# A change to a kernel

A Trainium2 kernel in Tile for eight cores. Each change is traced through the code before it is run; then its result is given, and at the end why.

## The inputs

From the reference program:

~~~python
kernel_name = 'mk_seq_preln_d1_jaxref_r8_d16aee'
_drawn_inputs = setup_float32
def setup_float32(seed: int=0):
    np.random.seed(seed)
    _w = jnp.asarray
    def _L0_attn_setup():
        import jax, jax.numpy as jnp
        import numpy as np
        LN_EPS = 1e-05
        def _phi(x):
            return jax.nn.elu(x) + 1.0
        key = jax.random.key(0)
        ks = jax.random.split(key, 5)
        B, N, D = (4, 1024, 128)
        s = 1.0 / np.sqrt(D)
        return {'H': jax.random.normal(ks[0], (B, N, D), dtype=jnp.float32), 'W_qkv': jax.random.normal(ks[1], (3 * D, D), dtype=jnp.float32) * s, 'b_qkv': jax.random.normal(ks[2], (3 * D,), dtype=jnp.float32) * 0.01, 'W_proj': jax.random.normal(ks[3], (D, D), dtype=jnp.float32) * s, 'b_proj': jax.random.normal(ks[4], (D,), dtype=jnp.float32) * 0.01, 'gamma': jnp.ones((D,), dtype=jnp.float32), 'beta': jnp.zeros((D,), dtype=jnp.float32)}
    _L0_attn_in = _L0_attn_setup()
    def _L0_ffn_setup():
        import jax, jax.numpy as jnp
        import numpy as np
        D_MODEL = 128
        HIDDEN = 512
        N_EXPERTS = 8
        TOP_K = 2
        key = jax.random.key(0)
        k_x, k_r, k_w1, k_w2 = jax.random.split(key, 4)
        x = jax.random.normal(k_x, (2, 128, D_MODEL), dtype=jnp.float32)
        Wr = jax.random.normal(k_r, (D_MODEL, N_EXPERTS), dtype=jnp.float32) * 0.02
        W1 = jax.random.normal(k_w1, (N_EXPERTS, D_MODEL, HIDDEN), dtype=jnp.float32) * 0.02
        W2 = jax.random.normal(k_w2, (N_EXPERTS, HIDDEN, D_MODEL), dtype=jnp.float32) * 0.02
        return {'x': x, 'Wr': Wr, 'W1': W1, 'W2': W2}
    _L0_ffn_in = _L0_ffn_setup()
    _d = {'L0_attn_H': _L0_attn_in['H'], 'L0_attn_W_qkv': _L0_attn_in['W_qkv'], 'L0_attn_b_qkv': _L0_attn_in['b_qkv'], 'L0_attn_W_proj': _L0_attn_in['W_proj'], 'L0_attn_b_proj': _L0_attn_in['b_proj'], 'L0_attn_gamma': _L0_attn_in['gamma'], 'L0_attn_beta': _L0_attn_in['beta'], 'L0_ffn_Wr': _L0_ffn_in['Wr'], 'L0_ffn_W1': _L0_ffn_in['W1'], 'L0_ffn_W2': _L0_ffn_in['W2']}
    _x0 = _d['L0_attn_H']
    _d['L0_attn_H'] = jax.random.normal(jax.random.fold_in(jax.random.key(0), 1), (16, 256, 128), dtype=_x0.dtype)
    del _x0
    return _d
def setup_float32(seed=0):
    import zlib
    import numpy as np
    out = dict(_drawn_inputs(seed))
    spreads = {'L0_attn_gamma': (1.0, 0.2), 'L0_attn_beta': (0.0, 0.1)}
    factors = {'L0_ffn_Wr': 4.756, 'L0_ffn_W1': 4.547, 'L0_ffn_W2': 4.492}
    for name, (base, spread) in spreads.items():
        noise = np.random.default_rng([zlib.crc32(name.encode()), seed]).standard_normal(out[name].shape)
        drawn = base * np.exp(spread * noise) if base else spread * noise
        out[name] = jnp.asarray(drawn.astype(out[name].dtype))
    for name, factor in factors.items():
        out[name] = (out[name] * factor).astype(out[name].dtype)
    return out
def setup_inputs():
    return {k: jnp.asarray(v).astype(jnp.bfloat16) for k, v in setup_float32(0).items()}
~~~

## The kernel

This version passes the check below.

~~~python
import numpy as np
import ml_dtypes
import concourse.tile as tile
import concourse.bass as bass
from concourse import mybir
from concourse.libnrt import PhysicalAddress, get_dma_mask_from_physical, logical_to_physical_core_id
BF = mybir.dt.bfloat16
F32 = mybir.dt.float32
F16 = mybir.dt.float16
I32 = mybir.dt.int32
ALU = mybir.AluOpType
ACT = mybir.ActivationFunctionType
AX = mybir.AxisListType
ET = mybir.EngineType
GROUP = [list(range(8))]
NS = 960
BIG = 12582912.0
def input_shard_spec():
    return {"L0_attn_H": (("core_a", "core_b", "hbm"), None, None)}
def _consts():
    p = np.arange(128)
    ident = np.eye(128)
    cen = ident - 1.0 / 128
    ltri = p[:, None] < p[None, :]
    h_row = p // 8
    h_col = (p // 8 % 4) * 4 + p // 32
    m = h_row[:, None] == h_col[None]
    e = np.arange(8)
    ehx = np.tile(np.concatenate([np.tile(e / 2.0, 4), -0.25 * np.ones(8)])[None], (128, 1))
    cb = np.concatenate([ident, cen, m, ltri, ehx], 1).astype(ml_dtypes.bfloat16)
    sel = np.zeros((128, 2, 2, 128))
    for t2 in range(2):
        for q in range(128):
            sel[q, t2, q % 2, q // 64 * 64 + t2 * 32 + q % 64 // 2] = 1
    sel = sel.reshape(128, 512).astype(ml_dtypes.bfloat16)
    mha = (p // 8 % 4)[:, None] == np.arange(4)[None]
    slot = p[:, None] + 128 * np.arange(8)[None]
    k = np.arange(7)
    row = np.concatenate([
        64 + 64 * e,
        [0], np.full(8, -BIG - 1),
        (k[:, None] + 6 - e[None]).ravel(),
    ])
    cf = np.concatenate([mha, slot, np.tile(row[None], (128, 1))], 1).astype(np.float32)
    return cb, sel, cf
def kernel(tc, ins, outs):
    nc = tc.nc
    H, Wqkv, bqkv = ins["L0_attn_H"], ins["L0_attn_W_qkv"], ins["L0_attn_b_qkv"]
    Wp, bp = ins["L0_attn_W_proj"], ins["L0_attn_b_proj"]
    gamma, beta = ins["L0_attn_gamma"], ins["L0_attn_beta"]
    Wr, W1, W2 = ins["L0_ffn_Wr"], ins["L0_ffn_W1"], ins["L0_ffn_W2"]
    out = outs[0]
    V, S, G, PE = nc.vector, nc.scalar, nc.gpsimd, nc.tensor
    cb_np, sel_np, cf_np = _consts()
    cbd = nc.inline_tensor(cb_np, name="cbd")
    seld = nc.inline_tensor(sel_np, name="seld")
    cfd = nc.inline_tensor(cf_np, name="cfd")
    with (
        tc.sbuf_pool(name="sb", bufs=1) as sb,
        tc.manual_schedule(engines={ET.PE, ET.SP, ET.Activation, ET.DVE, ET.Pool}),
    ):
        def T(shape, dt, name):
            return sb.tile(shape, dt, name=name)
        S.preload_act_table_set("natural_log_exp_and_others")
        h_sb = T([128, 4, 128], BF, "h_sb")
        for b in range(2):
            nc.sync.dma_start(out=h_sb[b * 64:(b + 1) * 64], in_=H[b].rearrange("(t r) d -> r t d", t=4))
        cb = T([128, 552], BF, "cb")
        nc.sync.dma_start(out=cb[:], in_=cbd[:, :])
        wq_sb = T([128, 3, 128], BF, "wq_sb")
        nc.sync.dma_start(out=wq_sb[:], in_=Wqkv[:, :].rearrange("(s p) c -> p s c", p=128))
        wp_sb = T([128, 128], BF, "wp_sb")
        nc.sync.dma_start(out=wp_sb[:], in_=Wp[:, :])
        wr_sb = T([128, 8], BF, "wr_sb")
        nc.sync.dma_start(out=wr_sb[:], in_=Wr[:, :])
        ga_c = T([128, 1], BF, "ga_c")
        nc.sync.dma_start(out=ga_c[:], in_=gamma[:, None])
        cf = T([128, 85], F32, "cf")
        nc.sync.dma_start(out=cf[:], in_=cfd[:, :])
        be_b = T([128, 128], BF, "be_b")
        nc.sync.dma_start(out=be_b[:], in_=beta[None, :].to_broadcast([128, 128]))
        bp_c = T([128, 1], BF, "bp_c")
        nc.sync.dma_start(out=bp_c[:], in_=bp[:, None])
        be_c = T([128, 1], BF, "be_c")
        nc.sync.dma_start(out=be_c[:], in_=beta[:, None])
        wall = T([128, 2, 8, 512], BF, "wall")
        wo = T([128, 7, 2, 512], BF, "wo")
        sel = T([128, 2, 2, 128], BF, "sel")
        for e in range(8):
            nc.sync.dma_start(out=wall[:, 0, e], in_=W1[e])
        nc.sync.dma_start(out=sel[:], in_=seld[:, :].rearrange("p (a b c) -> p a b c", a=2, b=2))
        for e in range(8):
            nc.sync.dma_start(out=wall[:, 1, e].rearrange("p (c d) -> p c d", c=4), in_=W2[e].rearrange("(c p) d -> p c d", p=128))
        bqz = T([128, 384], BF, "bqz")
        V.memset(bqz[:], 0.0)
        zw = T([128, 512], BF, "zw")
        V.memset(zw[:], 0.0)
        V.memset(bqz[0:2, 0:256], 1.0)
        onesq = T([128, 128], BF, "onesq")
        V.memset(onesq[:], 1.0)
        ones16 = T([128, 128], F16, "ones16")
        V.memset(ones16[:], 1.0)
        vx = T([128, 4, 132], BF, "vx")
        V.memset(vx[:, :, 128:132], 1.0)
        lg = T([128, 4, 9], F32, "lg")
        V.memset(lg[:], -3e38)
        rst = T([128, 4, 9], F32, "rst")
        V.memset(rst[:], 0.0)
        V.memset(rst[:, :, 0:1], -3e38)
        eps = T([128, 1], F32, "eps")
        V.memset(eps[:], 1e-5)
        mone = T([128, 1], F32, "mone")
        V.memset(mone[:], -1.0)
        mo = T([128, 9], F32, "mo")
        V.memset(mo[:], 7.0)
        xg = T([128, 1024], BF, "xg")
        ysl = T([128, 8, 128], BF, "ysl")
        V.memset(ysl[64:128, 7], 0.0)
        every = [T([128, 8, 256], BF, f"every{a}") for a in range(2)]
        G.dma_start(out=bqz[0:1, 256:384].rearrange("o (hb ha v) -> o hb ha v", hb=4, ha=4),
                    in_=bqkv[256:384].rearrange("(ha hb v) -> hb ha v", hb=4, ha=4)[None])
        G.dma_start(out=bqz[0:1, 0:256], in_=bqkv[None, 0:256])
        ioi = T([128, NS], I32, "ioi")
        G.iota(ioi[:], pattern=[[1, NS]], base=0, channel_multiplier=0)
        iof = T([128, NS], F16, "iof")
        G.tensor_copy(iof[:], ioi[:])
        ident, cen, mask, ltri, ehx = cb[:, 0:128], cb[:, 128:256], cb[:, 256:384], cb[:, 384:512], cb[:, 512:552]
        mha, slot = cf[:, 0:4], cf[:, 4:12]
        thr8, soff, k56 = cf[:, 12:20], cf[:, 20:29], cf[:, 29:85].rearrange("p (k e) -> p k e", k=7)
        with tc.psum_pool(name="ps", bufs=1) as ps:
            def warm(n, cols=256):
                wm = ps.tile([128, 512], F32, name=f"wm{nc.next_id()}", tag="b1")
                for _ in range(n):
                    PE.matmul(wm[:, 0:cols], lhsT=zw[:, 0:128], rhs=zw[:, 0:cols], start=True, stop=True)
            warm(13)
            HT_ps = ps.tile([128, 512], BF, name="HT_ps", tag="b2")
            for t in range(4):
                PE.transpose(HT_ps[:, t * 128:(t + 1) * 128], h_sb[:, t], ident)
            wT_ps = ps.tile([128, 384], BF, name="wT_ps", tag="b0")
            for s in range(3):
                PE.transpose(wT_ps[:, s * 128:(s + 1) * 128], wq_sb[:, s], ident)
            k_ps = [ps.tile([128, 2, 128], F32, name=f"k_ps{i}", tag=f"b{6 + i}") for i in range(2)]
            for i in range(2):
                PE.matmul(k_ps[i][:], lhsT=onesq[:], rhs=bqz[:, 128:256].unsqueeze(1).to_broadcast([128, 2, 128]), start=True, stop=False)
            wc_ps = ps.tile([128, 8], F32, name="wc_ps", tag="b3")
            PE.matmul(wc_ps[:], lhsT=cen, rhs=wr_sb[:], start=True, stop=True)
            st1 = T([128, 4, 6], F32, "st1")
            mv1 = T([128, 4, 2], F32, "mv1")
            r1 = T([128, 4], F32, "r1")
            xn = T([128, 4, 128], BF, "xn")
            for i in range(2):
                sl = slice(2 * i, 2 * i + 2)
                for t in (2 * i, 2 * i + 1):
                    V.bn_stats(st1[:, t], h_sb[:, t])
                for t in (2 * i, 2 * i + 1):
                    V.bn_aggr(mv1[:, t], st1[:, t])
                S.activation(r1[:, sl], mv1[:, sl, 1], ACT.Ln, bias=eps[:])
                S.activation(r1[:, sl], r1[:, sl], ACT.Exp, scale=-0.5)
            HT = T([128, 512], BF, "HT")
            for t in range(4):
                V.tensor_scalar(xn[:, t], h_sb[:, t], mv1[:, t, 0:1], r1[:, t:t + 1], op0=ALU.subtract, op1=ALU.mult)
            wT = T([128, 384], BF, "wT")
            S.copy(wT[:, 0:256], wT_ps[:, 0:256])
            S.copy(
                wT[:, 256:384].rearrange("p (hb ha v) -> p ha hb v", hb=4, ha=4),
                wT_ps[:, 256:384].rearrange("p (ha hb v) -> p ha hb v", hb=4, ha=4),
            )
            wrc = T([128, 8], F32, "wrc")
            S.copy(wrc[:], wc_ps[:])
            wpz = T([128, 4, 128], BF, "wpz")
            wpv = wp_sb[:].rearrange("e (it ig i2 v) -> e it i2 ig v", it=2, ig=4, i2=2)
            for k in range(4):
                G.tensor_copy(wpz[:, k].rearrange("p (a b c) -> p a b c", a=4, b=4), wpv[:, k // 2, k % 2].unsqueeze(2).to_broadcast([128, 4, 4, 8]))
            gaf = T([128, 1], F32, "gaf")
            G.tensor_copy(gaf[:], ga_c[:])
            gm9 = T([128, 9], F32, "gm9")
            G.tensor_scalar(gm9[:, 8:9], gaf[:], 1.0 / 128, None, op0=ALU.mult)
            G.tensor_scalar(gm9[:, 0:8], wrc[:], gaf[:], None, op0=ALU.mult)
            gmb = T([128, 137], BF, "gmb")
            G.tensor_copy(gmb[:, 128:137], gm9[:])
            gml = T([128, 9], BF, "gml")
            G.tensor_tensor(gml[:], gm9[:], gmb[:, 128:137], op=ALU.subtract)
            wrh = T([128, 8], BF, "wrh")
            G.tensor_copy(wrh[:], wrc[:])
            wrl = T([128, 8], BF, "wrl")
            G.tensor_tensor(wrl[:], wrc[:], wrh[:], op=ALU.subtract)
            q1 = T([128, 4], F32, "q1")
            G.tensor_scalar(q1[:], r1[:], 1.0, None, op0=ALU.add)
            xT_ps = [ps.tile([128, 256], BF, name=f"xT_ps{i}", tag=f"b{5 - i}") for i in range(2)]
            xT = T([128, 512], BF, "xT")
            wz1_ps = ps.tile([128, 4, 128], F32, name="wz1_ps", tag="b0")
            wzb = T([128, 2, 4, 128], BF, "wzb")
            for t in range(2):
                PE.transpose(xT_ps[0][:, t * 128:(t + 1) * 128], xn[:, t], ident)
            S.copy(xT[:, 0:256], xT_ps[0][:])
            for k in range(4):
                PE.matmul(wz1_ps[:, k], lhsT=wpz[:, k], rhs=cen, start=True, stop=True)
            for t in range(2):
                PE.transpose(xT_ps[1][:, t * 128:(t + 1) * 128], xn[:, 2 + t], ident)
            V.tensor_copy(xT[:, 256:512], xT_ps[1][:])
            V.tensor_copy(HT[:], HT_ps[:])
            S.copy(wzb[:, 0], wz1_ps[:])
            V.tensor_scalar(gmb[:, 0:128], cen, gaf[:], None, op0=ALU.mult)
            ek = T([128, 4, 128], BF, "ek")
            kk = T([128, 4, 128], BF, "kk")
            v_ps = ps.tile([128, 4, 128], F32, name="v_ps", tag="b3")
            PE.matmul(v_ps[:], lhsT=onesq[:], rhs=bqz[:, 256:384].unsqueeze(1).to_broadcast([128, 4, 128]), start=True, stop=False)
            for t in range(4):
                PE.matmul(k_ps[t // 2][:, t % 2], lhsT=xT[:, t * 128:(t + 1) * 128], rhs=wT[:, 128:256], start=False, stop=t % 2 == 1)
            for t in range(4):
                PE.matmul(v_ps[:, t], lhsT=xT[:, t * 128:(t + 1) * 128], rhs=wT[:, 256:384], start=False, stop=t == 3)
            q_ps = ps.tile([128, 512], F32, name="q_ps", tag="b0")
            PE.matmul(q_ps[:], lhsT=bqz[:, 0:128], rhs=onesq[:].unsqueeze(1).to_broadcast([128, 4, 128]), start=True, stop=False)
            xv = xT[:].rearrange("p (t b r i) -> p b i t r", t=4, b=2, r=4)
            for b in range(2):
                PE.matmul(q_ps[:, b * 256:(b + 1) * 256], lhsT=wT[:, 0:128], rhs=xv[:, b], start=False, stop=b == 1)
            R_ps = ps.tile([128, 137], F32, name="R_ps", tag="b2")
            PE.matmul(R_ps[:], lhsT=cen, rhs=gmb[:], start=True, stop=False)
            PE.matmul(R_ps[:, 128:137], lhsT=cen, rhs=gml[:], start=False, stop=True)
            Rb = T([128, 137], BF, "Rb")
            Rl = T([128, 9], BF, "Rl")
            for i in range(2):
                sl = slice(2 * i, 2 * i + 2)
                S.activation(ek[:, sl], k_ps[i][:], ACT.Exp, bias=mone[:])
                V.scalar_tensor_tensor(kk[:, sl], k_ps[i][:], 1.0, ek[:, sl], op0=ALU.max, op1=ALU.min)
            eqq = T([128, 512], BF, "eqq")
            S.activation(eqq[:], q_ps[:], ACT.Exp, bias=mone[:])
            S.copy(vx[:, :, 0:128], v_ps[:])
            S.copy(Rb[:], R_ps[:])
            g_ps = [ps.tile([128, 132], F32, name=f"g_ps{b}", tag=f"b{5 - b}") for b in range(2)]
            k1_ps = [ps.tile([128, 1], F32, name=f"k1_ps{b}", tag=f"b{6 + b}") for b in range(2)]
            warm(2)
            for t in range(4):
                for b in range(2):
                    PE.matmul(k1_ps[b][:], lhsT=kk[b * 64:(b + 1) * 64, t], rhs=vx[b * 64:(b + 1) * 64, t, 128:129], start=t == 0, stop=t == 3)
            warm(4)
            bsum = T([128, 1], F32, "bsum")
            V.tensor_reduce(bsum[:], be_b[:], axis=AX.X, op=ALU.add)
            wz1 = T([128, 4, 4, 128], BF, "wz1")
            wz2 = T([128, 4, 4, 128], BF, "wz2")
            wz3 = T([128, 4, 2, 4, 9], BF, "wz3")
            def masked(eng, dst, src, ha):
                eng.tensor_scalar(dst[:, ha], src, mha[:, ha:ha + 1], None, op0=ALU.mult)
            masked(V, wz1, wzb[:, 0], 0)
            kden = T([128, 2, 128], BF, "kden")
            kvbd = T([128, 2, 128], BF, "kvbd")
            for b in range(2):
                V.tensor_scalar(kden[:, b], mask, k1_ps[b][:], None, op0=ALU.mult)
            qT = T([128, 512], BF, "qT")
            V.scalar_tensor_tensor(qT[:], q_ps[:], 1.0, eqq[:], op0=ALU.max, op1=ALU.min)
            for t in range(4):
                for b in range(2):
                    PE.matmul(g_ps[b][:, 0:128], lhsT=kk[b * 64:(b + 1) * 64, t], rhs=vx[b * 64:(b + 1) * 64, t, 0:128], start=t == 0, stop=t == 3)
            for b in range(2):
                V.tensor_tensor(kvbd[:, b], g_ps[b][:, 0:128], mask, op=ALU.mult)
            V.tensor_tensor(Rl[:], R_ps[:, 128:137], Rb[:, 128:137], op=ALU.subtract)
            D_ps = ps.tile([128, 2, 2, 2, 4, 16], F32, name="D_ps", tag="b6")
            U_ps = ps.tile([128, 2, 2, 2, 4, 16], F32, name="U_ps", tag="b7")
            qv = qT[:].rearrange("p (b it ig i2 j) -> p b ig it i2 j", b=2, it=2, ig=4, i2=2)
            def heads(dst, w_):
                for b in range(2):
                    for hb in range(4):
                        for ig in range(4):
                            PE.matmul(dst[ig * 32:ig * 32 + 32, :, :, b, hb, :], lhsT=w_[:, b, hb * 32:hb * 32 + 32], rhs=qv[:, b, ig],
                                      start=True, stop=True)
            heads(D_ps, kden)
            heads(U_ps, kvbd)
            mix = ps.tile([128, 76], F32, name="mix", tag="b1")
            wz3_ps, lb_ps = mix[:, 0:36].rearrange("p (k c) -> p k c", k=4), mix[:, 36:76].rearrange("p (k c) -> p k c", k=5)
            for k in range(4):
                PE.matmul(wz3_ps[:, k], lhsT=wpz[:, k], rhs=Rb[:, 128:137], start=True, stop=False)
                PE.matmul(wz3_ps[:, k], lhsT=wpz[:, k], rhs=Rl[:], start=False, stop=True)
            for t in range(4):
                for n, r in enumerate((wrh, wrl)):
                    PE.matmul(lb_ps[:, t], lhsT=HT[:, t * 128:(t + 1) * 128], rhs=r[:], start=n == 0, stop=n == 1)
            for n, r in enumerate((wrh, wrl)):
                PE.matmul(lb_ps[:, 4], lhsT=be_c[:].to_broadcast([128, 128]), rhs=r[:], start=n == 0, stop=n == 1)
            wz2_ps = ps.tile([128, 4, 128], F32, name="wz2_ps", tag="b2")
            for k in range(4):
                PE.matmul(wz2_ps[:, k], lhsT=wpz[:, k], rhs=Rb[:, 0:128], start=True, stop=True)
            rinv = T([128, 2, 256], F32, "rinv")
            oT = T([128, 4, 128], BF, "oT")
            Dh = D_ps[:].rearrange("p it i2 b hb j -> p it (i2 b hb j)")
            Uh = U_ps[:].rearrange("p it i2 b hb j -> p it (i2 b hb j)")
            for it in range(2):
                S.activation(rinv[:, it], Dh[:, it], ACT.Ln)
            for it in range(2):
                S.activation(rinv[:, it], rinv[:, it], ACT.Exp, scale=-1.0)
            S.copy(wzb[:, 1], wz2_ps[:])
            masked(V, wz1, wzb[:, 0], 1)
            masked(V, wz1, wzb[:, 0], 2)
            lgb = T([128, 4, 8], F32, "lgb")
            V.tensor_tensor(lgb[:], lb_ps[:, 0:4], q1[:].unsqueeze(2).to_broadcast([128, 4, 8]), op=ALU.mult)
            masked(V, wz1, wzb[:, 0], 3)
            V.tensor_tensor(lgb[:], lgb[:], lb_ps[:, 4].unsqueeze(1).to_broadcast([128, 4, 8]), op=ALU.add)
            wz3b = T([128, 2, 4, 9], BF, "wz3b")
            V.tensor_copy(wz3b[:, 0], wz3_ps)
            for it in range(2):
                V.scalar_tensor_tensor(oT[:, 2 * it:2 * it + 2].rearrange("p a b -> p (a b)"), rinv[:, it], 1e6, Uh[:, it], op0=ALU.min, op1=ALU.mult)
                if it == 0:
                    V.tensor_tensor(wz3b[:, 1], wz3_ps, wz3b[:, 0], op=ALU.subtract)
            for ha in range(4):
                masked(V, wz3, wz3b[:], ha)
            for ha in (2, 3):
                S.activation(wz2[:, ha], wzb[:, 1], ACT.Copy, scale=mha[:, ha:ha + 1])
            base = T([128, 4, 128], F32, "base")
            for t in range(4):
                G.tensor_scalar(base[:, t], h_sb[:, t], mv1[:, t, 0:1], q1[:, t:t + 1], op0=ALU.subtract, op1=ALU.mult)
            bmean = T([128, 1], F32, "bmean")
            G.tensor_scalar(bmean[:], bsum[:], 1.0 / 128, None, op0=ALU.mult)
            bcen = T([128, 128], F32, "bcen")
            G.tensor_scalar(bcen[:], be_b[:], bmean[:], None, op0=ALU.subtract)
            G.tensor_tensor(base[:], base[:], bcen[:].unsqueeze(1).to_broadcast([128, 4, 128]), op=ALU.add)
            mub = T([128, 4], F32, "mub")
            G.tensor_scalar(mub[:], mv1[:, :, 0], bmean[:], None, op0=ALU.add)
            P1 = [ps.tile([128, 2, 128], F32, name=f"P1{i}", tag=f"b{4 * i}") for i in range(2)]
            P3 = ps.tile([128, 4, 9], F32, name="P3", tag="b3")
            P2 = [ps.tile([128, 2, 128], F32, name=f"P2{i}", tag=f"b{(2, 5)[i]}") for i in range(2)]
            bpl = bp_c[:].to_broadcast([128, 128])
            for dst, r, n in ((P1[0], cen, 2), (P1[1], cen, 2), (P2[0], Rb[:, 0:128], 2), (P2[1], Rb[:, 0:128], 2)):
                PE.matmul(dst[:], lhsT=bpl, rhs=r.unsqueeze(1).to_broadcast([128, n, 128]), start=True, stop=False)
            for n, r in enumerate((Rb[:, 128:137], Rl[:])):
                PE.matmul(P3[:], lhsT=bpl, rhs=r.unsqueeze(1).to_broadcast([128, 4, 9]), start=n == 0, stop=False)
            for ks, hs in (((0, 1), (2, 3, 0, 1)), ((2, 3), (2, 3)), ((2, 3), (0, 1))):
                for k in ks:
                    for ha in hs:
                        PE.matmul(P1[ha // 2][:, ha % 2], lhsT=oT[:, k], rhs=wz1[:, ha, k], start=False, stop=k == 3 and ha % 2 == 1)
            for ha in (2, 3):
                for k in range(4):
                    PE.matmul(P2[1][:, ha % 2], lhsT=oT[:, k], rhs=wz2[:, ha, k], start=False, stop=k == 3 and ha % 2 == 1)
            for hl in range(2):
                for k in range(4):
                    for ha in range(4):
                        PE.matmul(P3[:, ha], lhsT=oT[:, k], rhs=wz3[:, ha, hl, k], start=False, stop=hl == 1 and k == 3 and ha == 3)
            ss2 = T([128, 4], F32, "ss2")
            st2 = T([128, 2, 6], F32, "st2")
            mv2 = T([128, 2, 2], F32, "mv2")
            junk = T([128, 4, 128], BF, "junk")
            for t in range(2):
                S.activation(junk[:, t], P1[0][:, t], ACT.Square, accum_out=ss2[:, t:t + 1])
            for t in range(2):
                V.bn_stats(st2[:, t], P1[1][:, t])
            for t in range(2):
                V.bn_aggr(mv2[:, t], st2[:, t])
            for ha in (0, 1):
                masked(V, wz2, wzb[:, 1], ha)
            for ha in (0, 1):
                for k in range(4):
                    PE.matmul(P2[0][:, ha % 2], lhsT=oT[:, k], rhs=wz2[:, ha, k], start=False, stop=k == 3 and ha % 2 == 1)
            r2 = T([128, 4], F32, "r2")
            S.activation(r2[:, 0:2], ss2[:, 0:2], ACT.Ln, bias=eps[:], scale=1.0 / 128)
            S.activation(r2[:, 2:4], mv2[:, :, 1], ACT.Ln, bias=eps[:])
            S.activation(r2[:], r2[:], ACT.Exp, scale=-0.5)
            lgv = lg[:, :, 1:9]
            V.tensor_tensor(lgv, P3[:, :, 0:8], r2[:].unsqueeze(2).to_broadcast([128, 4, 8]), op=ALU.mult)
            V.tensor_tensor(lgv, lgv, lgb[:], op=ALU.add)
            seen = T([128, 4, 9], F32, "seen")
            V.tensor_tensor_scan(seen[:].rearrange("p a b -> p (a b)"), rst[:].rearrange("p a b -> p (a b)"), lg[:].rearrange("p a b -> p (a b)"), 0.0, op0=ALU.add, op1=ALU.max)
            m1 = seen[:, :, 8]
            eq = T([128, 4, 9], F32, "eq")
            V.tensor_tensor(eq[:], seen[:], m1.unsqueeze(2).to_broadcast([128, 4, 9]), op=ALU.is_equal)
            oh = T([128, 4, 8], BF, "oh")
            V.tensor_tensor(oh[:], eq[:, :, 1:9], eq[:, :, 0:8], op=ALU.subtract)
            mu = T([128, 4], F32, "mu")
            V.tensor_tensor(mu[:], P3[:, :, 8], r2[:], op=ALU.mult)
            t1 = T([128, 4, 128], F32, "t1")
            xs = T([128, 4, 128], F32, "xs")
            ss3 = T([128, 4], F32, "ss3")
            for t in (2, 3, 0, 1):
                S.activation(t1[:, t], P2[t // 2][:, t % 2], ACT.Copy, scale=r2[:, t:t + 1])
                G.tensor_tensor(xs[:, t], t1[:, t], base[:, t], op=ALU.add)
            for t in (2, 3, 0, 1):
                S.activation(junk[:, t], xs[:, t], ACT.Square, accum_out=ss3[:, t:t + 1])
            r3 = T([128, 4], F32, "r3")
            S.activation(r3[:], ss3[:], ACT.Ln, bias=eps[:], scale=1.0 / 128)
            S.activation(r3[:], r3[:], ACT.Exp, scale=-0.5)
            xc = T([128, 4, 128], BF, "xc")
            G.tensor_copy(xc[:], xs[:])
            S.preload_act_table_set("gelu_and_others")
        with tc.psum_pool(name="fps", bufs=1, reuse_waits="tile") as fp:
            def warm(n, cols=256):
                wm = fp.tile([128, 512], F32, name=f"wm{nc.next_id()}", tag="pr")
                for _ in range(n):
                    PE.matmul(wm[:, 0:cols], lhsT=zw[:, 0:128], rhs=zw[:, 0:cols], start=True, stop=True)
            rk = fp.tile([128, 5, 8], F32, name="rk", tag="rk")
            PE.matmul(rk[:].rearrange("p a b -> p (a b)"), lhsT=onesq[:], rhs=ehx, start=True, stop=False)
            warm(4)
            for u in range(4):
                PE.matmul(rk[:, u + 1:5], lhsT=onesq[:], rhs=oh[:, u].unsqueeze(1).to_broadcast([128, 4 - u, 8]), start=False, stop=False)
            PE.matmul(rk[:, 0:4], lhsT=ltri, rhs=oh[:], start=False, stop=True)
            warm(10)
            V.tensor_scalar(mo[:, 1:9], rk[:, 4], 0.9985 / 64, BIG, op0=ALU.mult, op1=ALU.add)
            ge = T([128, 4, 8], F32, "ge")
            V.tensor_tensor(ge[:], rk[:, 0:4], thr8.unsqueeze(1).to_broadcast([128, 4, 8]), op=ALU.is_ge)
            cum = T([128, 9], F32, "cum")
            V.tensor_tensor_scan(cum[:], soff, mo[:], 0.0, op0=ALU.add, op1=ALU.add)
            V.tensor_tensor(ge[:], ge[:], oh[:], op=ALU.mult)
            ro = T([128, 4, 16], F32, "ro")
            V.tensor_tensor(ro[:, :, 0:8], rk[:, 0:4], oh[:], op=ALU.mult)
            V.scalar_tensor_tensor(ro[:, :, 8:16], cum[:, 0:8].unsqueeze(1).to_broadcast([128, 4, 8]), 64.0, ge[:], op0=ALU.mult, op1=ALU.mult)
            pos = T([128, 4], F32, "pos")
            V.tensor_reduce(pos[:], ro[:], axis=AX.X, op=ALU.add)
            le = T([128, 7, 8], F32, "le")
            V.tensor_tensor(le[:], cum[:, 1:9].unsqueeze(1).to_broadcast([128, 7, 8]), k56, op=ALU.is_le)
            eoff = T([128, 7], F32, "eoff")
            V.tensor_reduce(eoff[:], le[:], axis=AX.X, op=ALU.add)
            eoi = T([128, 7], I32, "eoi")
            V.tensor_scalar(eoi[:], eoff[:], 7.0, None, op0=ALU.min)
            for k in range(7):
                eng = G if k % 2 else nc.sync
                reg = eng.value_load(eoi[0:1, k:k + 1], min_val=0, max_val=7)
                eng.dma_start(out=wo[:, k].unsqueeze(2), in_=wall[:, :, bass.ds(reg, 1)])
            P_ = [T([128, NS], BF, f"P{t}") for t in range(4)]
            xg_ps = [fp.tile([128, 512], F32, name=f"xg_ps{i}", tag=f"x{i}") for i in range(2)]
            half = (slice(0, 512), slice(512, NS))
            dg = T([128, 4, 128], F16, "dg")
            def w(layer, tl, c):
                return wall[:, layer, tl, c * 128:c * 128 + 128] if tl < 8 else wo[:, tl - 8, layer, c * 128:c * 128 + 128]
            h_ps, hT = {}, {}
            def layer1(pr):
                n = 2 if pr < 7 else 1
                h_ps[pr] = fp.tile([128, 4, 128], F32, name=f"h_ps{pr}", tag="h", bufs=2)
                hT[pr] = T([128, 4, 128], BF, f"hT{pr}")
                for q in range(n):
                    for c in range(4):
                        PE.matmul(h_ps[pr][:, c, q * 64:q * 64 + 64], lhsT=w(0, 2 * pr + q, c), rhs=xg[:, pr * 128 + q * 64:pr * 128 + q * 64 + 64], start=True, stop=True)
                S.activation(hT[pr][:, :, 0:64 * n], h_ps[pr][:, :, 0:64 * n], ACT.Gelu)
            def layer2(pr0):
                for pr in (pr0, pr0 + 1):
                    n = 2 if pr < 7 else 1
                    for c in range(4):
                        for q in range(n):
                            PE.matmul(y_ps[q * 64:q * 64 + 64, pr % 4], lhsT=hT[pr][:, c, q * 64:q * 64 + 64], rhs=w(1, 2 * pr + q, c), start=c == 0, stop=c == 3)
                if pr0 < 6:
                    V.tensor_copy(ysl[:, pr0:pr0 + 2], y_ps[:, pr0 % 4:pr0 % 4 + 2])
                else:
                    V.tensor_copy(ysl[:, 6], y_ps[:, 2])
                    V.tensor_copy(ysl[0:64, 7], y_ps[0:64, 3])
            def gather(i, ts, build=True):
                n = half[i].stop - half[i].start
                for t in ts:
                    if build:
                        V.tensor_scalar(P_[t][:, half[i]], iof[:, half[i]], pos[:, t:t + 1], r3[:, t:t + 1], op0=ALU.is_equal, op1=ALU.mult)
                    PE.matmul(xg_ps[i][:, 0:n], lhsT=xc[:, t], rhs=P_[t][:, half[i]], start=t == 0, stop=t == 3)
            gather(0, range(4))
            S.copy(xg[:, half[0]], xg_ps[0][:])
            gather(1, range(2))
            layer1(0)
            layer1(1)
            gather(1, (2, 3))
            S.copy(xg[:, half[1]], xg_ps[1][:, 0:NS - 512])
            for t in range(4):
                V.tensor_scalar(dg[:, t], ident, pos[:, t:t + 1], None, op0=ALU.mult)
            pr_ps = fp.tile([128, 2, 2, 2, 64], F32, name="pr_ps", tag="pr")
            prow = T([128, 512], F16, "prow")
            for t in range(4):
                PE.matmul(pr_ps[:, t // 2, :, t % 2, :], lhsT=ones16[:], rhs=dg[:, t], start=True, stop=True)
            S.copy(prow[:], pr_ps[:].rearrange("p a b t r -> p (a b t r)"))
            lg2 = T([128, 4, 8], F32, "lg2")
            V.scalar_tensor_tensor(lg2[:], oh[:], -1e30, lgv, op0=ALU.mult, op1=ALU.add)
            m2 = T([128, 4], F32, "m2")
            V.tensor_reduce(m2[:], lg2[:], axis=AX.X, op=ALU.max)
            z = T([128, 4], F32, "z")
            V.tensor_tensor(z[:], m1, m2[:], op=ALU.subtract)
            V.tensor_tensor(z[:], z[:], r3[:], op=ALU.mult)
            S.activation(z[:], z[:], ACT.Tanh, scale=0.5)
            zb = T([128, 4], BF, "zb")
            PT = [T([128, 512], BF, f"PT{s}") for s in range(8)]
            xz = T([128, 4, 128], BF, "xz")
            def perm(pr):
                V.tensor_scalar(PT[pr][:], prow[:], slot[:, pr:pr + 1], None, op0=ALU.is_equal)
            def unsort(pr, halves=(0, 1)):
                for a in halves:
                    for s in range(2):
                        PE.matmul(out_ps[2 * a + s][:], lhsT=PT[pr][:, a * 256 + s:a * 256 + 256:2], rhs=ysl[:, pr], start=pr == 0, stop=pr == 7)
            G.tensor_tensor(mu[:], mu[:], mub[:], op=ALU.add)
            for t in range(4):
                G.tensor_scalar(xz[:, t], xs[:, t], mu[:, t:t + 1], None, op0=ALU.add)
            V.tensor_scalar(zb[:], z[:], 0.5, 0.5, op0=ALU.mult, op1=ALU.add)
            X_ps = fp.tile([128, 4, 128], F32, name="X_ps", tag="x1")
            zp = T([128, 4], F32, "zp")
            X = T([128, 4, 128], F32, "X")
            y_ps = fp.tile([128, 4, 128], F32, name="y_ps", tag="x0")
            perm(0)
            perm(1)
            layer1(2)
            layer1(3)
            layer2(0)
            perm(2)
            perm(3)
            layer1(4)
            layer1(5)
            out_ps = [fp.tile([128, 128], F32, name=f"out_ps{t}", tag=g) for t, g in enumerate(("rk", "pr", "sp", "y0"))]
            unsort(0)
            unsort(1)
            perm(4)
            perm(5)
            layer2(2)
            layer1(6)
            layer1(7)
            perm(6)
            perm(7)
            unsort(2)
            unsort(3)
            for k in range(4):
                a, s = divmod(k, 2)
                for t2 in range(2):
                    PE.matmul(X_ps[:, k], lhsT=sel[:, t2, s], rhs=xz[:, 2 * a + t2], start=t2 == 0, stop=t2 == 1)
            S.copy(X[:], X_ps[:])
            layer2(4)
            zp_ps = fp.tile([128, 4], F32, name="zp_ps", tag="x1")
            for k in range(4):
                a, s = divmod(k, 2)
                for t2 in range(2):
                    PE.matmul(zp_ps[:, k:k + 1], lhsT=sel[:, t2, s], rhs=zb[:, 2 * a + t2:2 * a + t2 + 1], start=t2 == 0, stop=t2 == 1)
            unsort(4)
            unsort(5)
            layer2(6)
            V.tensor_copy(zp[:], zp_ps[:])
            for a in range(2):
                for pr in (6, 7):
                    unsort(pr, (a,))
            res = [T([128, 2, 128], BF, f"res{a}") for a in range(2)]
            for k in range(4):
                V.scalar_tensor_tensor(res[k // 2][:, k % 2], out_ps[k][:], zp[:, k:k + 1], X[:, k], op0=ALU.mult, op1=ALU.add)
            with tc.collective(replica_groups=GROUP, shared_outs=[e[:] for e in every], sems=4) as cc:
                for arm in tc.SwitchCoreId([ET.Pool], n=256):
                    rank = arm.logical % 8
                    me = arm.pa.phys
                    route = []
                    for r in range(8):
                        src = logical_to_physical_core_id(arm.logical - rank + r, arm.node_id_4, trn_type="TRN2")
                        dst = logical_to_physical_core_id(arm.logical - rank, arm.node_id_4, trn_type="TRN2")
                        route.append((src, dst, get_dma_mask_from_physical(src, dst)))
                    src, dst, mask = route[rank]
                    assert src == me, (src, me)
                    to = PhysicalAddress.from_phys(dst, node_id=arm.node_id_4)
                    for a in range(2):
                        for b in range(2):
                            rows = slice(b * 64, b * 64 + 64)
                            cc.remote_dma(every[a][rows, rank], res[a][rows].rearrange("p s d -> p (s d)"), remote_sem=cc.sems[2 * a + b],
                                          pid=to.pnc, routing_id=to.rid, dma_engine_mask=mask)
                    if rank == 0:
                        for k in range(4):
                            cc.wait_inc(cc.sems[k], sum(bin(m).count("1") for _, _, m in route), acquire=[every[k // 2][k % 2 * 64:k % 2 * 64 + 64]])
            ov = out.rearrange("(r b) (a y s) d -> a b y r (s d)", r=8, b=2, a=2, s=2)
            with tc.If(nc.partition_id() == 0):
                for a in range(2):
                    for b, eng in ((0, nc.sync), (1, nc.scalar)):
                        eng.dma_start(out=ov[a, b], in_=every[a][b * 64:(b + 1) * 64])
~~~

## The check

Each version is built for the chip and then run in the instruction-level simulator with its race detector on. The run must end, and the outputs must be finite and agree with the reference within bounds. A version can fail by a data race, a semaphore race, a deadlock, NaN or inf, wrong values, a read of memory that it has not written, or a refusal by the build. The simulator fills memory that was never written with NaN and refuses most reads of bytes that still belong to an earlier tile. Tile gives a tile its slot at its first write; tiles of one tag take their slots in the order in which the code first writes them, while other ready work may be reordered; a deadlock over slots is found when the kernel is built.

## Change 1, to the kernel above

~~~diff
--- before.py
+++ after.py
@@ -116,7 +116,7 @@
         xg = T([128, 1024], BF, "xg")
         ysl = T([128, 8, 128], BF, "ysl")
         V.memset(ysl[64:128, 7], 0.0)
-        every = [T([128, 8, 256], BF, f"every{a}") for a in range(2)]
+        every = [T([128, 7, 256], BF, f"every{a}") for a in range(2)]
         G.dma_start(out=bqz[0:1, 256:384].rearrange("o (hb ha v) -> o hb ha v", hb=4, ha=4),
                     in_=bqkv[256:384].rearrange("(ha hb v) -> hb ha v", hb=4, ha=4)[None])
         G.dma_start(out=bqz[0:1, 0:256], in_=bqkv[None, 0:256])
@@ -363,32 +363,35 @@
             V.tensor_tensor(oh[:], eq[:, :, 1:9], eq[:, :, 0:8], op=ALU.subtract)
             mu = T([128, 4], F32, "mu")
             V.tensor_tensor(mu[:], P3[:, :, 8], r2[:], op=ALU.mult)
-            t1 = T([128, 4, 128], F32, "t1")
+            t1 = T([128, 2, 128], F32, "t1")
             xs = T([128, 4, 128], F32, "xs")
+            xc = T([128, 4, 128], BF, "xc")
             ss3 = T([128, 4], F32, "ss3")
-            for t in (2, 3, 0, 1):
-                S.activation(t1[:, t], P2[t // 2][:, t % 2], ACT.Copy, scale=r2[:, t:t + 1])
-                G.tensor_tensor(xs[:, t], t1[:, t], base[:, t], op=ALU.add)
+            for t in (2, 3):
+                S.activation(t1[:, t - 2], P2[1][:, t - 2], ACT.Copy, scale=r2[:, t:t + 1])
+                G.tensor_tensor(xs[:, t], t1[:, t - 2], base[:, t], op=ALU.add)
+            G.tensor_copy(xc[:, 2:4], xs[:, 2:4])
+            for t in (0, 1):
+                V.scalar_tensor_tensor(xs[:, t], P2[0][:, t], r2[:, t:t + 1], base[:, t], op0=ALU.mult, op1=ALU.add)
+            G.tensor_copy(xc[:, 0:2], xs[:, 0:2])
             for t in (2, 3, 0, 1):
                 S.activation(junk[:, t], xs[:, t], ACT.Square, accum_out=ss3[:, t:t + 1])
             r3 = T([128, 4], F32, "r3")
             S.activation(r3[:], ss3[:], ACT.Ln, bias=eps[:], scale=1.0 / 128)
             S.activation(r3[:], r3[:], ACT.Exp, scale=-0.5)
-            xc = T([128, 4, 128], BF, "xc")
-            G.tensor_copy(xc[:], xs[:])
             S.preload_act_table_set("gelu_and_others")
         with tc.psum_pool(name="fps", bufs=1, reuse_waits="tile") as fp:
-            def warm(n, cols=256):
-                wm = fp.tile([128, 512], F32, name=f"wm{nc.next_id()}", tag="pr")
+            def warm(n, tag, cols=256):
+                wm = fp.tile([128, 512], F32, name=f"wm{nc.next_id()}", tag=tag)
                 for _ in range(n):
                     PE.matmul(wm[:, 0:cols], lhsT=zw[:, 0:128], rhs=zw[:, 0:cols], start=True, stop=True)
+            warm(4, "rk")
             rk = fp.tile([128, 5, 8], F32, name="rk", tag="rk")
             PE.matmul(rk[:].rearrange("p a b -> p (a b)"), lhsT=onesq[:], rhs=ehx, start=True, stop=False)
-            warm(4)
             for u in range(4):
                 PE.matmul(rk[:, u + 1:5], lhsT=onesq[:], rhs=oh[:, u].unsqueeze(1).to_broadcast([128, 4 - u, 8]), start=False, stop=False)
             PE.matmul(rk[:, 0:4], lhsT=ltri, rhs=oh[:], start=False, stop=True)
-            warm(10)
+            warm(6, "pr")
             V.tensor_scalar(mo[:, 1:9], rk[:, 4], 0.9985 / 64, BIG, op0=ALU.mult, op1=ALU.add)
             ge = T([128, 4, 8], F32, "ge")
             V.tensor_tensor(ge[:], rk[:, 0:4], thr8.unsqueeze(1).to_broadcast([128, 4, 8]), op=ALU.is_ge)
@@ -398,21 +401,24 @@
             ro = T([128, 4, 16], F32, "ro")
             V.tensor_tensor(ro[:, :, 0:8], rk[:, 0:4], oh[:], op=ALU.mult)
             V.scalar_tensor_tensor(ro[:, :, 8:16], cum[:, 0:8].unsqueeze(1).to_broadcast([128, 4, 8]), 64.0, ge[:], op0=ALU.mult, op1=ALU.mult)
+            le = T([128, 7, 8], F32, "le")
+            V.tensor_tensor(le[:], cum[:, 1:9].unsqueeze(1).to_broadcast([128, 7, 8]), k56, op=ALU.is_le)
             pos = T([128, 4], F32, "pos")
             V.tensor_reduce(pos[:], ro[:], axis=AX.X, op=ALU.add)
-            le = T([128, 7, 8], F32, "le")
-            V.tensor_tensor(le[:], cum[:, 1:9].unsqueeze(1).to_broadcast([128, 7, 8]), k56, op=ALU.is_le)
             eoff = T([128, 7], F32, "eoff")
             V.tensor_reduce(eoff[:], le[:], axis=AX.X, op=ALU.add)
             eoi = T([128, 7], I32, "eoi")
             V.tensor_scalar(eoi[:], eoff[:], 7.0, None, op0=ALU.min)
-            for k in range(7):
-                eng = G if k % 2 else nc.sync
-                reg = eng.value_load(eoi[0:1, k:k + 1], min_val=0, max_val=7)
-                eng.dma_start(out=wo[:, k].unsqueeze(2), in_=wall[:, :, bass.ds(reg, 1)])
+            for k in (0, 2, 1, 4, 3, 6, 5):
+                if k in (2, 4, 6):
+                    reg = nc.sync.value_load(eoi[0:1, k:k + 1], min_val=0, max_val=7)
+                    nc.sync.dma_start(out=wo[:, k].unsqueeze(2), in_=wall[:, :, bass.ds(reg, 1)])
+                else:
+                    reg = G.value_load(eoi[0:1, k:k + 1], min_val=0, max_val=7)
+                    G.tensor_copy(wo[:, k].unsqueeze(2), wall[:, :, bass.ds(reg, 1)])
             P_ = [T([128, NS], BF, f"P{t}") for t in range(4)]
-            xg_ps = [fp.tile([128, 512], F32, name=f"xg_ps{i}", tag=f"x{i}") for i in range(2)]
-            half = (slice(0, 512), slice(512, NS))
+            part = (slice(0, 256), slice(256, 512), slice(512, NS))
+            xg_ps = [fp.tile([128, p_.stop - p_.start], F32, name=f"xg_ps{i}", tag=("x0", "x1", "y0")[i]) for i, p_ in enumerate(part)]
             dg = T([128, 4, 128], F16, "dg")
             def w(layer, tl, c):
                 return wall[:, layer, tl, c * 128:c * 128 + 128] if tl < 8 else wo[:, tl - 8, layer, c * 128:c * 128 + 128]
@@ -436,26 +442,19 @@
                 else:
                     V.tensor_copy(ysl[:, 6], y_ps[:, 2])
                     V.tensor_copy(ysl[0:64, 7], y_ps[0:64, 3])
-            def gather(i, ts, build=True):
-                n = half[i].stop - half[i].start
-                for t in ts:
-                    if build:
-                        V.tensor_scalar(P_[t][:, half[i]], iof[:, half[i]], pos[:, t:t + 1], r3[:, t:t + 1], op0=ALU.is_equal, op1=ALU.mult)
-                    PE.matmul(xg_ps[i][:, 0:n], lhsT=xc[:, t], rhs=P_[t][:, half[i]], start=t == 0, stop=t == 3)
-            gather(0, range(4))
-            S.copy(xg[:, half[0]], xg_ps[0][:])
-            gather(1, range(2))
+            def scatter(i):
+                for t in range(4):
+                    V.tensor_scalar(P_[t][:, part[i]], iof[:, part[i]], pos[:, t:t + 1], r3[:, t:t + 1], op0=ALU.is_equal, op1=ALU.mult)
+            def gather(i):
+                for t in range(4):
+                    PE.matmul(xg_ps[i][:], lhsT=xc[:, t], rhs=P_[t][:, part[i]], start=t == 0, stop=t == 3)
+                S.copy(xg[:, part[i]], xg_ps[i][:])
+            scatter(0)
+            gather(0)
+            scatter(1)
+            gather(1)
             layer1(0)
             layer1(1)
-            gather(1, (2, 3))
-            S.copy(xg[:, half[1]], xg_ps[1][:, 0:NS - 512])
-            for t in range(4):
-                V.tensor_scalar(dg[:, t], ident, pos[:, t:t + 1], None, op0=ALU.mult)
-            pr_ps = fp.tile([128, 2, 2, 2, 64], F32, name="pr_ps", tag="pr")
-            prow = T([128, 512], F16, "prow")
-            for t in range(4):
-                PE.matmul(pr_ps[:, t // 2, :, t % 2, :], lhsT=ones16[:], rhs=dg[:, t], start=True, stop=True)
-            S.copy(prow[:], pr_ps[:].rearrange("p a b t r -> p (a b t r)"))
             lg2 = T([128, 4, 8], F32, "lg2")
             V.scalar_tensor_tensor(lg2[:], oh[:], -1e30, lgv, op0=ALU.mult, op1=ALU.add)
             m2 = T([128, 4], F32, "m2")
@@ -465,6 +464,10 @@
             V.tensor_tensor(z[:], z[:], r3[:], op=ALU.mult)
             S.activation(z[:], z[:], ACT.Tanh, scale=0.5)
             zb = T([128, 4], BF, "zb")
+            for t in range(4):
+                V.tensor_scalar(dg[:, t], ident, pos[:, t:t + 1], None, op0=ALU.mult)
+            V.tensor_scalar(zb[:], z[:], 0.5, 0.5, op0=ALU.mult, op1=ALU.add)
+            scatter(2)
             PT = [T([128, 512], BF, f"PT{s}") for s in range(8)]
             xz = T([128, 4, 128], BF, "xz")
             def perm(pr):
@@ -476,54 +479,59 @@
             G.tensor_tensor(mu[:], mu[:], mub[:], op=ALU.add)
             for t in range(4):
                 G.tensor_scalar(xz[:, t], xs[:, t], mu[:, t:t + 1], None, op0=ALU.add)
-            V.tensor_scalar(zb[:], z[:], 0.5, 0.5, op0=ALU.mult, op1=ALU.add)
+            pr_ps = fp.tile([128, 2, 2, 2, 64], F32, name="pr_ps", tag="pr")
+            prow = T([128, 512], F16, "prow")
             X_ps = fp.tile([128, 4, 128], F32, name="X_ps", tag="x1")
             zp = T([128, 4], F32, "zp")
             X = T([128, 4, 128], F32, "X")
             y_ps = fp.tile([128, 4, 128], F32, name="y_ps", tag="x0")
+            layer1(2)
+            layer1(3)
+            for t in range(4):
+                PE.matmul(pr_ps[:, t // 2, :, t % 2, :], lhsT=ones16[:], rhs=dg[:, t], start=True, stop=True)
+            S.copy(prow[:], pr_ps[:].rearrange("p a b t r -> p (a b t r)"))
             perm(0)
             perm(1)
-            layer1(2)
-            layer1(3)
             layer2(0)
+            zp_ps = fp.tile([128, 4], F32, name="zp_ps", tag="sp")
+            for k in range(4):
+                a, s = divmod(k, 2)
+                for t2 in range(2):
+                    PE.matmul(zp_ps[:, k:k + 1], lhsT=sel[:, t2, s], rhs=zb[:, 2 * a + t2:2 * a + t2 + 1], start=t2 == 0, stop=t2 == 1)
+            V.tensor_copy(zp[:], zp_ps[:])
+            gather(2)
             perm(2)
             perm(3)
-            layer1(4)
-            layer1(5)
+            layer2(2)
             out_ps = [fp.tile([128, 128], F32, name=f"out_ps{t}", tag=g) for t, g in enumerate(("rk", "pr", "sp", "y0"))]
             unsort(0)
             unsort(1)
+            layer1(4)
+            layer1(5)
             perm(4)
             perm(5)
-            layer2(2)
+            unsort(2)
+            unsort(3)
             layer1(6)
             layer1(7)
+            layer2(4)
             perm(6)
             perm(7)
-            unsort(2)
-            unsort(3)
             for k in range(4):
                 a, s = divmod(k, 2)
                 for t2 in range(2):
                     PE.matmul(X_ps[:, k], lhsT=sel[:, t2, s], rhs=xz[:, 2 * a + t2], start=t2 == 0, stop=t2 == 1)
             S.copy(X[:], X_ps[:])
-            layer2(4)
-            zp_ps = fp.tile([128, 4], F32, name="zp_ps", tag="x1")
-            for k in range(4):
-                a, s = divmod(k, 2)
-                for t2 in range(2):
-                    PE.matmul(zp_ps[:, k:k + 1], lhsT=sel[:, t2, s], rhs=zb[:, 2 * a + t2:2 * a + t2 + 1], start=t2 == 0, stop=t2 == 1)
+            layer2(6)
             unsort(4)
             unsort(5)
-            layer2(6)
-            V.tensor_copy(zp[:], zp_ps[:])
             for a in range(2):
                 for pr in (6, 7):
                     unsort(pr, (a,))
             res = [T([128, 2, 128], BF, f"res{a}") for a in range(2)]
             for k in range(4):
                 V.scalar_tensor_tensor(res[k // 2][:, k % 2], out_ps[k][:], zp[:, k:k + 1], X[:, k], op0=ALU.mult, op1=ALU.add)
-            with tc.collective(replica_groups=GROUP, shared_outs=[e[:] for e in every], sems=4) as cc:
+            with tc.collective(replica_groups=GROUP, shared_outs=[e[:] for e in every], sems=8) as cc:
                 for arm in tc.SwitchCoreId([ET.Pool], n=256):
                     rank = arm.logical % 8
                     me = arm.pa.phys
@@ -535,16 +543,23 @@
                     src, dst, mask = route[rank]
                     assert src == me, (src, me)
                     to = PhysicalAddress.from_phys(dst, node_id=arm.node_id_4)
-                    for a in range(2):
-                        for b in range(2):
-                            rows = slice(b * 64, b * 64 + 64)
-                            cc.remote_dma(every[a][rows, rank], res[a][rows].rearrange("p s d -> p (s d)"), remote_sem=cc.sems[2 * a + b],
-                                          pid=to.pnc, routing_id=to.rid, dma_engine_mask=mask)
-                    if rank == 0:
-                        for k in range(4):
-                            cc.wait_inc(cc.sems[k], sum(bin(m).count("1") for _, _, m in route), acquire=[every[k // 2][k % 2 * 64:k % 2 * 64 + 64]])
+                    if rank:
+                        for a in range(2):
+                            for c in range(4):
+                                rows = slice(c * 32, c * 32 + 32)
+                                cc.remote_dma(every[a][rows, rank - 1], res[a][rows].rearrange("p s d -> p (s d)"), remote_sem=cc.sems[4 * a + c],
+                                              pid=to.pnc, routing_id=to.rid, dma_engine_mask=mask)
+                    else:
+                        cc.wait_entry_barrier(synchronizes=[e[:] for e in every])
+                        for k in range(8):
+                            cc.wait_inc(cc.sems[k], sum(bin(m).count("1") for _, _, m in route[1:]), acquire=[every[k // 4][k % 4 * 32:k % 4 * 32 + 32]])
+            own = out.rearrange("(r b) (a y s) d -> a r b y (s d)", r=8, b=2, a=2, s=2)
+            for a in range(2):
+                for b, eng in ((0, nc.sync), (1, nc.scalar)):
+                    eng.dma_start(out=own[a, 0, b], in_=res[a][b * 64:b * 64 + 64].rearrange("y s d -> y (s d)"))
             ov = out.rearrange("(r b) (a y s) d -> a b y r (s d)", r=8, b=2, a=2, s=2)
             with tc.If(nc.partition_id() == 0):
-                for a in range(2):
-                    for b, eng in ((0, nc.sync), (1, nc.scalar)):
-                        eng.dma_start(out=ov[a, b], in_=every[a][b * 64:(b + 1) * 64])
+                for k in range(8):
+                    a, b, h = k // 4, k // 2 % 2, k % 2
+                    eng = nc.scalar if k % 2 else nc.sync
+                    eng.dma_start(out=ov[a, b, h * 32:h * 32 + 32, 1:8], in_=every[a][k % 4 * 32:k % 4 * 32 + 32])
~~~

### Trace

1. The diff, hunk by hunk.
 - `every` shrinks from `[128, 8, 256]` to `[128, 7, 256]`.
 - `t1` has 2 slots. `xs` for t=0,1 moves to DVE, straight from `P2[0]`. `xc` is copied in halves.
 - `warm` takes a tag: `warm(4, "rk")` before `rk`, and `warm(6, "pr")`.
 - `le` moves before `pos`. Expert slots k=0,1,3,5 become `G.tensor_copy`; 2,4,6 stay SP DMAs.
 - `xg_ps` becomes three tiles on tags x0, x1, y0. `half` becomes `part`, and `gather` splits into `scatter` and `gather`.
 - `dg`, `pr_ps`, `zb`, `zp_ps` (tag x1 to sp), the layers, perms and unsorts are reordered.
 - The collective has 8 semaphores and 32-row pieces. Rank 0 does not send; it calls `wait_entry_barrier`.
 - `own` stores are added outside the `If`; the gathered stores cover `1:8`.

2. The `xs` change. For t=2, `t1[:, 0]` takes `P2[1][:, 0]`; for t=3, `t1[:, 1]` takes `P2[1][:, 1]`. GpSimd reads only `t1` and `base`, both SBUF. For t=0,1 DVE has one PSUM tensor input `P2[0][:, t]`, a `[128,1]` scalar and SBUF `base`. The Trainium skill's PSUM page limits a VectorE instruction to one PSUM tensor input, so this is legal. The value P2·r2+base is unchanged. ACT reads `P2[1]` (tag b5) while DVE reads `P2[0]` (tag b2): different banks. `xc[:, 2:4]` follows the two Pool adds and `xc[:, 0:2]` follows the DVE writes; all four slots are written before `gather(0)`. Tile tracks these tiles.

3. PSUM space. Tags are rk, pr, x0, x1, y0, sp and h with two buffers: 8 banks exactly. The largest tile is 512 fp32, one bank; `xg_ps2` is 448 columns, 1792 bytes. It fits.

4. Slot order by first write, in PE program order.
 - rk: wm, `rk`, `out_ps0`.
 - pr: wm, `pr_ps`, `out_ps1`.
 - x0: `xg_ps0`, `y_ps`.
 - x1: `xg_ps1`, `X_ps`.
 - sp: `zp_ps`, `out_ps2`.
 - y0: `xg_ps2`, `out_ps3`.
 - h: `h_ps0` to `h_ps7`, in order.

 Does any successor get written before its predecessor's last read is issued? `y_ps` is first written in `layer2(0)`, after `S.copy(xg[:, part[0]], ...)`. `X_ps` comes after the part 1 copy. `out_ps` begins at `unsort(0)`, after the rk arithmetic, the `prow` copy, `V.tensor_copy(zp[:], zp_ps[:])` and `gather(2)`'s copy. None does.

5. Could the fixed engine orders form a cycle?
 - DVE: `scatter(0)`, `scatter(1)`, `z`, `dg`, `zb`, `scatter(2)`, `perm(0)`, `perm(1)`, ysl 0-1, `zp`, `perm(2)`, `perm(3)`, ysl 2-3.
 - ACT: xg part 0, xg part 1, gelu 0, 1, tanh, gelu 2, 3, `prow`, xg part 2, gelu 4 to 7, `X`.
 - PE: gather 0, 1, layer1 0 to 3, `pr_ps`, layer2(0), `zp_ps`, gather 2, layer2(2), unsort 0, 1, layer1 4, 5.

 `zb` on DVE waits for tanh, which waits for gelu 1; that needs only gathers 0 and 1, hence scatters 0 and 1, earlier on DVE. `perm(0)` waits for `prow`, which needs `dg` (earlier on DVE) and gelu 2, 3. `h_ps2` waits for gelu 0, ahead on ACT. Gather 2 waits for `scatter(2)`, earlier than the perms.

6. The same test at the end. `h_ps6` waits for gelu 4; `layer2(4)` needs gelu 4 and 5 and the release of the bank of `y_ps` by the ysl 0-1 and ysl 2-3 copies. `X` follows gelu 7 on ACT, and `layer2(6)` does not read `X`. The last unsorts need perms 6 and 7 and ysl 6-7. Every wait points backward, so no cycle.

7. Gather ranges. Parts are 0:256, 256:512 and 512:960. `layer1(0)` reads 0:128, `layer1(3)` reads 384:512, both copied by then. `layer1(4)` reads 512:640 and `layer1(7)` reads 896:960, all after part 2's copy. `P_[t]` columns are written by `scatter(i)` before `gather(i)`. No unwritten column of `xg` is reached.

8. Accumulation flags. Each gather starts at t=0 and stops at t=3 in its own bank. `zp_ps` and `X_ps` hold pairs that close before the next start in that bank, so clearing the bank's bits loses no open sum. `layer2` interleaves q=0 (partitions 0-63) and q=1 (64-127), different quadrants. In `unsort`, four different tiles stay open across pr, each alone in its bank; layer matmuls in between go to h and x0.

9. Expert copies. Slots {0,1,3,5} and {2,4,6} cover all seven once. Source `wall[:, :, bass.ds(reg, 1)]` is `[128, 2, 1, 512]`; destination `wo[:, k].unsqueeze(2)` is the same shape. The register is loaded on Pool and used on Pool, both operands are SBUF bf16, and each Q7 core keeps its own partitions. Is a register offset legal on a Pool compute operand? The Trainium skill's SBUF page speaks of start addresses held in registers for engine operands; the offset is a multiple of 512 bf16 elements, so alignment holds. Writers and `layer1(4)` onward are linked by tile tracking. This is a build risk only.

10. SBUF. `every` falls by 2·512 bytes and `t1` by 1024 bytes per partition; nothing else grows.

11. Collective indices. k = 4a+c covers rows 32c to 32c+31 of `every[a]`. Senders 1 to 7 fill slots 0 to 6. Each semaphore gets one DMA from each of seven senders, and the wait sums popcounts over `route[1:]`, exactly those seven. Rank 0's own increments are removed from both sides. Different pieces use different semaphores, so no wait can be met by another piece.

12. Can a peer write before rank 0 is ready? Previously rank 0 was itself a sender; now its arm has `cc.wait_entry_barrier(synchronizes=[e[:] for e in every])` before its waits. The barrier's builder code is not printed; its arguments name the `every` tiles, but whether this call is what holds a peer's write is not shown.

13. Output mapping. For k=5: a=1, b=0, h=1, rows 32:64 of `every[1]`, going to `ov[1, 0, 32:64, 1:8]`, shape `[32, 7, 256]`, matching. Slot rank-1 lands at r=rank. `own[a, 0, b]` is `[64, 256]` from `res[a][b*64:b*64+64]`, filling r=0.

14. The `own` stores run on every core. Would cores 1 to 7 corrupt r=0? That needs one shared `out`. The passing code ships every result into core 0's SBUF and stores only there, which fits a private `out` per core with core 0's being compared; the allocation is not printed. `res` is only read by both the remote DMA and the store. Core 0's two store sets hit r=0 and r=1..7, disjoint.

15. Weighing. No cycle, uninitialised read or miscounted semaphore was found. The riskiest new access is the ungated `own` store, closed for core 0 by `1:8` on the gathered stores; behind it come the explicit entry barrier and the register-indexed Pool copy. The forecast is that the check passes.

Verdict before the run: it passes the check (chance of passing: 77 in 100).

### Result

The version passed the check.

## Why change 1 passed

A near version read memory that it had not written, or went out of bounds:

~~~text
concourse.bass_interp.WorkerFailure: Worker process crashed during simulation: 1 (exit code 1), 2 (exit code 1), 3 (exit code 1), 4 (exit code 1), 5 (exit code 1), 6 (exit code 1), 7 (exit code 1), 8 (exit code 1)
Worker 1 raised ValueError: res0_990: access pattern [[16384, 2], [1, 16384]] at element offset 0, with 2-byte elements, spans bytes [0, 32768) of each partition, counted from the tensor's first byte there, but the tensor's bytes there are [0, 512). On trn2 a run past the end does not wrap into the next partition: it lands on whatever is allocated after the tensor in the same one. Keep the access inside the tensor, or allocate one tensor that covers the whole range
[cut]
~~~

From that version to this one:

~~~diff
--- before.py
+++ after.py
@@ -555,6 +555,7 @@
                             cc.wait_inc(cc.sems[k], sum(bin(m).count("1") for _, _, m in route[1:]), acquire=[every[k // 4][k % 4 * 32:k % 4 * 32 + 32]])
             own = out.rearrange("(r b) (a y s) d -> a r b y (s d)", r=8, b=2, a=2, s=2)
-            nc.sync.dma_start(out=own[0, 0], in_=res[0][:].rearrange("(b y) s d -> b y (s d)", b=2))
-            nc.scalar.dma_start(out=own[1, 0], in_=res[1][:].rearrange("(b y) s d -> b y (s d)", b=2))
+            for a in range(2):
+                for b, eng in ((0, nc.sync), (1, nc.scalar)):
+                    eng.dma_start(out=own[a, 0, b], in_=res[a][b * 64:b * 64 + 64].rearrange("y s d -> y (s d)"))
             ov = out.rearrange("(r b) (a y s) d -> a b y r (s d)", r=8, b=2, a=2, s=2)
             with tc.If(nc.partition_id() == 0):
~~~

The near version broke at the new `own` store. Its source must take partitions from dim 0 alone, as the Trainium skill's DMA page says of SBUF-side patterns. Each `res[a]` is `[128, 2, 128]` bf16: 256 elements, 512 bytes per partition.

The near version used `res[0][:].rearrange("(b y) s d -> b y (s d)", b=2)`. That makes dim 0 the two batches, with a step of 64 rows, 64·256 = 16384 elements. The 64 rows of `y` and their `s d` fold into one later run of 16384 elements, which is taken inside one partition. The message shows it: `[[16384, 2], [1, 16384]]` spans bytes `[0, 32768)` of each partition where the tensor has `[0, 512)`. The passing lines slice first, `res[a][b * 64:b * 64 + 64]`, so dim 0 stays 64 partitions and only `s d` merges, matching `own[a, 0, b]`, `[64, 256]`.

The collective also holds. Seven senders fill slots `rank - 1` = 0 to 6, with a separate semaphore for each of the eight 32-row pieces. `wait_inc` only declares the count over `route[1:]`; the eight `acquire=` slices, four of 32 rows per `every[a]`, make the gathered stores wait. `wait_entry_barrier` now stands in rank 0's arm, which no longer sends; its code is not printed. Gathered stores write `1:8`, `own` writes r=0, so they are disjoint.

The trace in hindsight. The forecast was right. Step 13 decided it: it shaped the `own` source as `[64, 256]`, though it did not name the partition rule that the near version broke.

Steps 12 and 14 rested on unprinted code, the entry barrier and the allocation of `out`; step 9 left the register-offset Pool copy as a build risk. The pass settles that the build accepts the copy and that the detector and the comparison accept the barrier and the ungated stores. A chip was not run.

To carry over. When a store from SBUF is added, check that the source pattern takes its partitions from dim 0 alone: slice partition ranges into separate DMAs rather than splitting the partition dim with a rearrange, and compare the span with the tensor's bytes per partition.
